# A change to a kernel

A Trainium2 kernel in Tile for eight cores. Each change is traced through the code before it is run; then its result is given, and at the end why.

## The inputs

From the reference program:

~~~python
kernel_name = 'mk_xattn_ffn_d1_seqx_r4_076a68'
~~~

The reference program's inputs, by name, type and shape, before any split over the cores:

~~~text
x: bfloat16 [4, 512, 1024]
ctx_4096: bfloat16 [4, 64, 1024]
L0_xattn_Wq: bfloat16 [1536, 1024]
L0_xattn_Wk: bfloat16 [384, 1024]
L0_xattn_Wv: bfloat16 [384, 1024]
L0_xattn_Wo: bfloat16 [1024, 1536]
L0_ffn_gate_w: bfloat16 [1024, 8]
L0_ffn_up_w: bfloat16 [1024, 2048]
L0_ffn_down_w: bfloat16 [2048, 1024]
L0_ffn_fc1_w: bfloat16 [1024, 512]
L0_ffn_fc2_w: bfloat16 [512, 1024]
L0_ffn_expert_w: bfloat16 [512, 512]
L0_ffn_ln_gamma: bfloat16 [1024]
L0_ffn_ln_beta: bfloat16 [1024]
~~~

## The kernel

This version passes the check below.

~~~python
from concourse import mybir
import concourse.bass as bass
from concourse.masks import make_identity
from concourse.replica_groups import get_cc_xor_peer_info
BF = mybir.dt.bfloat16
F32 = mybir.dt.float32
I32 = mybir.dt.int32
ALU = mybir.AluOpType
AF = mybir.ActivationFunctionType
POOL = mybir.EngineType.Pool
PE, SP = mybir.EngineType.PE, mybir.EngineType.SP
EPS = 1e-5
SCALE = 96.0 ** -0.5
ALL = [list(range(8))]
ARMS = 256
SAFE_LO, SAFE_HI = 1e-30, 1e30
def input_shard_spec():
    return {
        "x": (("core_a", "core_b"), "hbm", None),
        "ctx_4096": (("core_a", "core_b"), "hbm", None),
    }
def route(arm, xor):
    p = get_cc_xor_peer_info(arm.logical, xor, node_id_4=arm.node_id_4)
    return dict(pid=p.peer_pid, routing_id=p.peer_routing_id, dma_engine_mask=p.peer_dma_mask)
def kernel(tc, ins, outs):
    nc = tc.nc
    x, ctx = ins["x"], ins["ctx_4096"]
    Wq, Wk, Wv, Wo = (ins["L0_xattn_" + n] for n in ("Wq", "Wk", "Wv", "Wo"))
    gate_w, up_w, down_w, fc1_w, fc2_w, exp_w, gamma, beta = (
        ins["L0_ffn_" + n]
        for n in ("gate_w", "up_w", "down_w", "fc1_w", "fc2_w", "expert_w", "ln_gamma", "ln_beta")
    )
    out = outs[0]
    with (
        tc.sbuf_pool(name="w", bufs=1) as wp,
        tc.sbuf_pool(name="a", bufs=1) as ap,
        tc.sbuf_pool(name="t", bufs=2) as tp,
        tc.psum_pool(name="psb", bufs=2) as psb,
        tc.psum_pool(name="pss", bufs=4) as pss,
        tc.manual_schedule(engines={PE, SP}),
    ):
        wsrc = wp.tile([128, 512], BF, name="wsrc")
        nc.vector.memset(wsrc[:], 0.0)
        eps = wp.tile([128, 1], F32, name="eps")
        nc.vector.memset(eps[:], EPS)
        warm = pss.tile([128, 512], F32, name="sm")
        for _ in range(11):
            nc.tensor.matmul(warm[:], lhsT=wsrc[:, :128], rhs=wsrc[:], start=True, stop=True)
        wdst = wp.tile([128, 1], F32, name="wdst")
        nc.scalar.activation(wdst[:], eps[:], AF.Sqrt)
        xo = ap.tile([128, 2, 1024], BF, name="xo")
        for t in range(2):
            for n in range(2):
                cs = slice(n * 512, n * 512 + 512)
                (nc.sync if n == 0 else nc.scalar).dma_start(out=xo[:, t, cs], in_=x[0, t * 128 : t * 128 + 128, cs])
        hT = ap.tile([128, 8, 288], BF, name="hT")
        nc.sync.dma_start_transpose(out=hT[:, :, 256:288], in_=ctx[0])
        def load_T(w, rows, name, tag=None, width=None, cuts=()):
            n = w.shape[1] // 128
            full = wp.tile([128, width or n * rows], BF, name=name, tag=tag or name)
            t = full[:, : n * rows].rearrange("p (k r) -> p k r", r=rows)
            wfull[name] = full
            for a, b in zip((0,) + cuts, cuts + (rows,)):
                nc.sync.dma_start_transpose(out=t[:, :, a:b], in_=w[a:b, :])
                marks.append(t[0:1, 0, b - 1 : b])
            return t
        def load_N(w, name, pieces=1, tag=None):
            n = w.shape[0] // 128
            t = wp.tile([128, n, w.shape[1]], BF, name=name, tag=tag or name)
            for i in range(pieces):
                a, b = i * n // pieces, (i + 1) * n // pieces
                nc.sync.dma_start(out=t[:, a:b, :], in_=w[a * 128 : b * 128, :].rearrange("(k p) n -> p k n", p=128))
            return t
        wfull, marks = {}, []
        WkT = load_T(Wk, 384, "WkT")
        WvT = load_T(Wv, 384, "WvT")
        WqT = load_T(Wq, 1536, "WqT", tag="bigA", width=16384, cuts=(384, 768))
        ident = wp.tile([128, 128], BF, name="ident")
        make_identity(nc, ident[:])
        onef = wp.tile([128, 1], F32, name="onef")
        nc.vector.memset(onef[:], 1.0)
        ones = wp.tile([128, 128], BF, name="ones")
        nc.gpsimd.memset(ones[:], 1.0)
        V = nc.vector
        def rsqrt(var, r):
            nc.scalar.activation(r, var, AF.Sqrt, bias=eps[:, 0:1])
            V.reciprocal(r, r)
        def ln_stats(srcs):
            st = tp.tile([128, len(srcs), 6], F32, name="st")
            for i, s in enumerate(srcs):
                V.bn_stats(out=st[:, i, :], in_=s)
            mv = tp.tile([128, 2], F32, name="mv")
            V.bn_aggr(out=mv[:], in_=st[:].rearrange("p a b -> p (a b)"))
            r = tp.tile([128, 1], F32, name="r")
            rsqrt(mv[:, 1:2], r[:])
            return mv, r
        cnt = [0]
        def evac(o, i):
            cnt[0] += 1
            (nc.vector.tensor_copy if cnt[0] % 2 else nc.scalar.copy)(o, i)
        def ln(src):
            mv, r = ln_stats([src[:, :512], src[:, 512:]])
            xn = tp.tile([128, 1024], BF, name="xn")
            V.tensor_scalar(
                out=xn[:], in0=src, scalar1=mv[:, 0:1], scalar2=r[:, 0:1], op0=ALU.subtract, op1=ALU.mult
            )
            return xn
        def tr(xn, dst, cp=evac):
            for g in range(2):
                pt = pss.tile([128, 4, 128], BF, name="sm")
                for j in range(4):
                    nc.tensor.transpose(pt[:, j, :], xn[:, (4 * g + j) * 128 : (4 * g + j + 1) * 128], ident[:])
                cp(dst[:, 4 * g : 4 * g + 4, :], pt[:])
        for t in range(2):
            tr(ln(xo[:, t, :]), hT[:, :, t * 128 : (t + 1) * 128])
        PIECES = [(0, 0, 96, 0, 0), (0, 96, 32, 1, 0), (1, 0, 32, 1, 32), (1, 32, 32, 1, 64), (1, 64, 64, 2, 0),
                  (2, 0, 32, 2, 64), (2, 32, 32, 3, 0), (2, 64, 32, 3, 32), (2, 96, 32, 3, 64)]
        def proj96(WT, base, dst, n, w, dve):
            ps = pss.tile([128, 512], F32, name="sm")
            for k in range(8):
                nc.tensor.matmul(
                    ps[:, :n],
                    lhsT=WT[:, k, base + 128 * w : base + 128 * w + 128],
                    rhs=hT[:, k, 0:n],
                    start=(k == 0),
                    stop=(k == 7),
                )
            for tl, p0, c, h, d0 in PIECES:
                if tl == w:
                    (nc.vector.tensor_copy if h in dve else nc.scalar.copy)(dst[d0 : d0 + c, h, 0:n], ps[p0 : p0 + c, :n])
        kT = ap.tile([96, 4, 288], BF, name="kT")
        kO = ap.tile([96, 4, 288], BF, name="kO")
        vT = ap.tile([128, 2, 4, 97], BF, name="vT")
        vO = ap.tile([128, 2, 4, 97], BF, name="vO")
        vC = ap.tile([128, 4, 97], BF, name="vC")
        for w in range(3):
            proj96(WkT, 0, kT, 288, w, (0, 2))
        nc.gpsimd.memset(vT[:, :, :, 96:97], 1.0)
        nc.gpsimd.memset(vC[:], 0.0)
        for g in range(4):
            lo = 32 * (g % 2)
            nc.gpsimd.memset(vC[lo : lo + 32, g, 96:97], 1.0)
        for t in range(2):
            ps = pss.tile([128, 512], F32, name="sm")
            for k in range(8):
                nc.tensor.matmul(
                    ps[:, :384], lhsT=hT[:, k, t * 128 : (t + 1) * 128], rhs=WvT[:, k, :], start=(k == 0), stop=(k == 7)
                )
            evac(vT[:, t, :, 0:96], ps[:, :384].rearrange("p (h d) -> p h d", d=96))
        ps = pss.tile([128, 512], F32, name="sm")
        for k in range(8):
            for g in range(4):
                nc.tensor.matmul(
                    ps[32 * g : 32 * g + 32, :96],
                    lhsT=hT[:, k, 256:288],
                    rhs=WvT[:, k, 96 * g : 96 * g + 96],
                    start=(k == 0),
                    stop=(k == 7),
                    tile_position=(0, 32 * g),
                )
        for g in range(4):
            lo = 32 * (g % 2)
            evac(vC[lo : lo + 32, g, 0:96], ps[32 * g : 32 * g + 32, :96])
        nc.scalar.activation(wdst[0:96, :], kT[:, 3, 0:1], AF.Exp)
        for m in marks:
            nc.gpsimd.tensor_copy(kO[0:1, 0, 0:1], m[0:1])
        with tc.collective(replica_groups=ALL, shared_outs=[kO[:], vO[:], vC[64:128]], sems=2, alternate_barrier_sems=True) as cc:
            for arm in tc.SwitchCoreId([POOL], n=ARMS):
                r = route(arm, 1)
                n = r["dma_engine_mask"].bit_count()
                cc.remote_dma(kO[:], kT[:], remote_sem=cc.sems[0], **r)
                cc.remote_dma(vC[64:128], vC[0:64], remote_sem=cc.sems[1], **r)
                cc.remote_dma(vO[:], vT[:], remote_sem=cc.sems[1], **r)
                cc.wait_inc(cc.sems[0], n, acquire=[kO[:]])
                cc.wait_inc(cc.sems[1], 2 * n, acquire=[vO[:], vC[64:128]])
        wfull["WoT"] = wp.tile([128, 16384], BF, name="WoT", tag="bigB")
        WoT = wfull["WoT"][:, :12288].rearrange("p (k r) -> p k r", r=1024)
        nc.gpsimd.tensor_copy(WoT[0:1, 0, 0:1], kO[0:1, 0, 0:1])
        nc.gpsimd.tensor_copy(WoT[0:1, 0, 0:1], vO[0:1, 0, 0, 0:1])
        for a in (0, 512):
            nc.sync.dma_start_transpose(out=WoT[:, :, a : a + 512], in_=Wo[a : a + 512, :])
        nc.gpsimd.memset(wfull["WoT"][:, 12288:16384], 0.0)
        up = wp.tile([128, 8, 2048], BF, name="up")
        fc1 = wp.tile([128, 8, 512], BF, name="fc1")
        nc.sync.dma_start(out=fc1[:], in_=fc1_w[:, :].rearrange("(k p) n -> p k n", p=128))
        gw = load_N(gate_w, "gw")
        for i in range(2):
            nc.sync.dma_start(
                out=up[:, 4 * i : 4 * i + 4, :], in_=up_w[512 * i : 512 * i + 512, :].rearrange("(k p) n -> p k n", p=128)
            )
        ex = load_N(exp_w, "ex")
        fc2 = load_N(fc2_w, "fc2")
        gb = wp.tile([128, 2, 1024], BF, name="gb", tag="WvT")
        gam, bet = gb[:, 0, :], gb[:, 1, :]
        gs = {f: ap.tile([128, 1024 // f], BF, name="gs%d" % f) for f in (4,)}
        nc.sync.dma_start(out=gam, in_=gamma[:].unsqueeze(0).to_broadcast([128, 1024]))
        nc.sync.dma_start(out=bet, in_=beta[:].unsqueeze(0).to_broadcast([128, 1024]))
        for f, g in gs.items():
            n, w = 128 // f, 1024 // f
            for j in range(f):
                nc.sync.dma_start(
                    out=g[n * j : n * j + n, :], in_=gamma[w * j : w * j + w].unsqueeze(0).to_broadcast([n, w])
                )
        dn = load_N(down_w, "dn", 2, tag="bigA")
        qT = ap.tile([128, 16, 256], BF, name="qT")[0:96]
        oT = ap.tile([128, 12, 256], BF, name="oT")
        rcs = ap.tile([128, 32], F32, name="rcs")
        P, PT, OB = {}, {}, {}
        def Q(g, w):
            proj96(WqT, 384 * g, qT[:, 4 * g : 4 * g + 4, :], 256, w, ((0, 2), (0, 1, 2), range(4), range(4))[g])
        def S(g, t):
            if t % 2 == 0:
                P[g, t // 2] = tp.tile([128, 2, 1024], BF, name="P", bufs=6)
            src = kT if t < 2 else kO
            ps = psb.tile([128, 2, 512], F32, name="big")
            for j in range(2):
                nc.tensor.matmul(
                    ps[:, j, :],
                    lhsT=src[:, g, (t % 2) * 128 : (t % 2) * 128 + 128],
                    rhs=qT[:, 4 * g + 2 * j : 4 * g + 2 * j + 2, :],
                    start=True,
                    stop=True,
                )
            nc.scalar.activation(P[g, t // 2][:, t % 2, :], ps[:].rearrange("p a b -> p (a b)"), AF.Exp, scale=SCALE)
        def T(g0):
            pt = PT[g0] = PT[g0 + 1] = tp.tile([128, 1024], BF, name="pt")
            ps = psb.tile([128, 2, 512], F32, name="big")
            for j in range(2):
                for i in range(4):
                    g = g0 + i % 2
                    nc.tensor.matmul(
                        ps[32 * i : 32 * i + 32, j, :],
                        lhsT=(kT if i < 2 else kO)[:, g, 256:288],
                        rhs=qT[:, 4 * g + 2 * j : 4 * g + 2 * j + 2, :],
                        start=True,
                        stop=True,
                        tile_position=(0, 32 * i),
                    )
            nc.scalar.activation(pt[:], ps[:].rearrange("p a b -> p (a b)"), AF.Exp, scale=SCALE)
        def AV(g, q):
            ps = pss.tile([128, 512], F32, name="sm")
            for h in range(4):
                c0 = h * 256 + q * 128
                o = ps[:, h * 97 : h * 97 + 97]
                for t in range(4):
                    vv = (vT if t < 2 else vO)[:, t % 2, g, :]
                    nc.tensor.matmul(
                        o, lhsT=P[g, t // 2][:, t % 2, c0 : c0 + 128], rhs=vv, start=(t == 0), stop=False
                    )
                nc.tensor.matmul(o, lhsT=PT[g][:, c0 : c0 + 128], rhs=vC[:, g, :], start=False, stop=True)
            pv = ps[:, 0:388].rearrange("p (h d) -> p h d", d=97)
            rc = rcs[:, 8 * g + 4 * q : 8 * g + 4 * q + 4].unsqueeze(2)
            nc.vector.reciprocal(rc, pv[:, :, 96:97])
            ob = OB[g, q] = tp.tile([128, 384], BF, name="ob", bufs=3)
            nc.vector.tensor_tensor(
                out=ob[:].rearrange("p (h d) -> p h d", d=96),
                in0=pv[:, :, 0:96],
                in1=rc.to_broadcast([128, 4, 96]),
                op=ALU.mult,
            )
        def OT(g, q):
            pt2 = pss.tile([128, 3, 128], BF, name="sm")
            for j in range(3):
                nc.tensor.transpose(pt2[:, j, :], OB[g, q][:, 128 * j : 128 * j + 128], ident[:])
            V.tensor_copy(oT[:, 3 * g : 3 * g + 3, q * 128 : q * 128 + 128], pt2[:])
        Q(0, 0), Q(0, 1), Q(0, 2)
        Q(1, 0), Q(1, 1), S(0, 0), Q(1, 2), S(0, 1)
        Q(2, 0), Q(2, 1), S(1, 0), Q(2, 2), S(1, 1), Q(3, 0)
        T(0), S(0, 2), Q(3, 1), S(0, 3), Q(3, 2), S(1, 2), AV(0, 0), S(1, 3), AV(0, 1), OT(0, 0)
        S(2, 0), OT(0, 1), AV(1, 0), S(2, 1), S(2, 2), AV(1, 1), S(2, 3), OT(1, 0), T(2), OT(1, 1)
        S(3, 0), AV(2, 0), S(3, 1), AV(2, 1), S(3, 2), OT(2, 0), S(3, 3), OT(2, 1)
        okm = ap.tile([128, 2, 32], F32, name="okm")
        bad = ap.tile([1, 1], I32, name="bad")
        def guard():
            V.tensor_scalar(out=okm[:, 0, :], in0=rcs[:], scalar1=SAFE_LO, scalar2=None, op0=ALU.is_gt)
            V.scalar_tensor_tensor(
                out=okm[:, 1, :], in0=rcs[:], scalar=SAFE_HI, in1=okm[:, 0, :], op0=ALU.is_lt, op1=ALU.mult
            )
        def guard_sum():
            ps = pss.tile([128, 512], F32, name="sm")
            nc.tensor.matmul(ps[0:1, 0:32], lhsT=onef[:], rhs=okm[:, 1, :], start=True, stop=True)
            n = tp.tile([1, 1], F32, name="nok")
            V.tensor_reduce(out=n[:], in_=ps[0:1, 0:32], axis=mybir.AxisListType.X, op=ALU.add)
            V.tensor_scalar(out=bad[:], in0=n[:], scalar1=4095.5, scalar2=None, op0=ALU.is_lt)
        def flat(t):
            return t.rearrange("p a b -> p (a b)")
        def exact_attention():
            qf, kf, of = flat(qT[:]), flat(kT[:]), flat(kO[:])
            vf = [t.rearrange("p a b -> p (a b)") for t in (vT[:, 0], vT[:, 1], vC[:], vO[:, 0], vO[:, 1])]
            o4 = oT[:].rearrange("p (g j) c -> p g j c", j=3)
            with tc.For_i(0, 4, 2) as g0, tc.For_i(0, 256, 128) as q0:
                obs = [tp.tile([128, 384], BF, name="ob", bufs=3) for _ in range(2)]
                with tc.For_i(0, 4, 1) as h:
                    for par in range(2):
                        g = g0 + par
                        ps = [pss.tile([128, 512], F32, name="sm") for _ in range(2)]
                        ql = qf[:, bass.ds(g * 1024 + q0 + h * 256, 128)]
                        nc.tensor.matmul(ps[0][:, :288], lhsT=ql, rhs=kf[:, bass.ds(g * 288, 288)], start=True, stop=True)
                        nc.tensor.matmul(ps[1][:, :288], lhsT=ql, rhs=of[:, bass.ds(g * 288, 288)], start=True, stop=True)
                        mx = tp.tile([128, 3], F32, name="mx")
                        V.tensor_reduce(out=mx[:, 0:1], in_=ps[0][:, :288], axis=mybir.AxisListType.X, op=ALU.max)
                        V.tensor_reduce(out=mx[:, 1:2], in_=ps[1][:, :288], axis=mybir.AxisListType.X, op=ALU.max)
                        V.tensor_tensor(out=mx[:, 2:3], in0=mx[:, 0:1], in1=mx[:, 1:2], op=ALU.max)
                        V.tensor_scalar(out=mx[:, 2:3], in0=mx[:, 2:3], scalar1=-SCALE, scalar2=None, op0=ALU.mult)
                        pf = tp.tile([128, 2048], BF, name="pf", tag="P", bufs=6)
                        p, pT = pf[:, 0:640], pf[:, 640:1280].rearrange("p (t q) -> p t q", t=5)
                        c = 256 + 32 * par
                        V.memset(p[:, 256:384], 0.0)
                        for o, i in (
                            (p[:, 0:256], ps[0][:, :256]),
                            (p[:, c : c + 32], ps[0][:, 256:288]),
                            (p[:, c + 64 : c + 96], ps[1][:, 256:288]),
                            (p[:, 384:640], ps[1][:, :256]),
                        ):
                            nc.scalar.activation(o, i, AF.Exp, bias=mx[:, 2:3], scale=SCALE)
                        for t0, n in ((0, 3), (3, 2)):
                            pt = pss.tile([128, 4, 128], BF, name="sm")
                            for t in range(n):
                                nc.tensor.transpose(pt[:, t, :], p[:, (t0 + t) * 128 : (t0 + t + 1) * 128], ident[:])
                            V.tensor_copy(pT[:, t0 : t0 + n, :], pt[:, 0:n, :])
                        po = pss.tile([128, 512], F32, name="sm")
                        for t, v in enumerate(vf):
                            nc.tensor.matmul(
                                po[:, :97], lhsT=pT[:, t, :], rhs=v[:, bass.ds(g * 97, 97)], start=(t == 0), stop=(t == 4)
                            )
                        rc = tp.tile([128, 1], F32, name="rc1")
                        V.reciprocal(rc[:], po[:, 96:97])
                        V.tensor_scalar(
                            out=obs[par][:, bass.ds(h * 96, 96)],
                            in0=po[:, 0:96],
                            scalar1=rc[:, 0:1],
                            scalar2=None,
                            op0=ALU.mult,
                        )
                for par in range(2):
                    pt2 = pss.tile([128, 3, 128], BF, name="sm")
                    for j in range(3):
                        nc.tensor.transpose(pt2[:, j, :], obs[par][:, 128 * j : 128 * j + 128], ident[:])
                    V.tensor_copy(o4[:, bass.ds(g0 + par, 1), :, bass.ds(q0, 128)], pt2[:].unsqueeze(1))
        x1 = [tp.tile([128, 1024], F32, name="x1", tag="P", bufs=6) for _ in range(2)]
        nT = ap.tile([128, 8, 256], BF, name="nT", tag="hT")
        rwb = ap.tile([128, 256], F32, name="rwb")
        xn2 = [None, None]
        def wo(q, ps, n, cs):
            for c in cs:
                nc.tensor.matmul(
                    ps,
                    lhsT=oT[:, c, q * 128 : q * 128 + 128],
                    rhs=WoT[:, c, n * 512 : n * 512 + 512],
                    start=(c == 0),
                    stop=(c == 11),
                )
        st2 = [tp.tile([128, 2, 6], F32, name="st2") for _ in range(2)]
        def add_x(q, ps, n):
            cs = slice(n * 512, n * 512 + 512)
            V.tensor_tensor(out=x1[q][:, cs], in0=ps, in1=xo[:, q, cs], op=ALU.add)
            V.bn_stats(out=st2[q][:, n, :], in_=x1[q][:, cs])
        def ln2(q):
            mv = tp.tile([128, 2], F32, name="mv")
            V.bn_aggr(out=mv[:], in_=st2[q][:].rearrange("p a b -> p (a b)"))
            r = tp.tile([128, 1], F32, name="r")
            rsqrt(mv[:, 1:2], r[:])
            xn2[q] = tp.tile([128, 1024], BF, name="xn")
            V.tensor_scalar(
                out=xn2[q][:], in0=x1[q][:], scalar1=mv[:, 0:1], scalar2=r[:, 0:1], op0=ALU.subtract, op1=ALU.mult
            )
        def bank():
            return psb.tile([128, 2, 512], F32, name="big")[:, 0, :]
        pw = [bank(), bank()]
        wo(0, pw[0], 0, range(6))
        AV(3, 0), AV(3, 1)
        guard()
        wo(0, pw[0], 0, range(6, 9))
        wo(0, pw[1], 1, range(3))
        OT(3, 0)
        guard_sum()
        wo(0, pw[1], 1, range(3, 6))
        wo(0, pw[0], 0, range(9, 12))
        OT(3, 1)
        wo(0, pw[1], 1, range(6, 12))
        flag = nc.values_load(bad[:], min_val=0, max_val=1)
        with tc.If(flag == 1):
            exact_attention()
            for n in range(2):
                wo(0, pw[n], n, range(1))
            with tc.For_i(1, 11, 1) as c:
                for n in range(2):
                    nc.tensor.matmul(
                        pw[n],
                        lhsT=flat(oT[:])[:, bass.ds(c * 256, 128)],
                        rhs=flat(WoT)[:, bass.ds(c * 1024 + n * 512, 512)],
                        start=False,
                        stop=False,
                    )
            for n in range(2):
                wo(0, pw[n], n, range(11, 12))
        for n in range(2):
            add_x(0, pw[n], n)
        ln2(0)
        pw = [pss.tile([128, 512], F32, name="sm")[:] for _ in range(2)]
        for c in range(0, 9, 3):
            for n in range(2):
                wo(1, pw[n], n, range(c, c + 3))
        tr(xn2[0], nT[:, :, 0:128])
        for n in range(2):
            wo(1, pw[n], n, range(9, 12))
        for n in range(2):
            add_x(1, pw[n], n)
        ln2(1)
        ev = wfull["WoT"]
        GROUPS = [(0, 1), (128, 4), (160, 4), (192, 4), (224, 4)]
        sizes = [8192 // f for _, f in GROUPS]
        evs = [
            ev[:, sum(sizes[:i]) : sum(sizes[: i + 1])].rearrange("p (s c) -> p s c", s=8) for i in range(5)
        ]
        xe = wp.tile([128, 2, 4, 256], BF, name="xe", tag="WkT")
        xl, eo = xe[:, 0], xe[:, 1]
        xbc = ap.tile([128, 2048], BF, name="xbc", tag="qT")
        res = [xbc[:, sum(sizes[:i]) // 8 : sum(sizes[: i + 1]) // 8] for i in range(5)]
        pms, msk = {}, {}
        for f in (4,):
            n = 128 // f
            pms[f] = ap.tile([128, 128], F32, name="pm%d" % f)
            msk[f] = ap.tile([128, f, 6], F32, name="msk%d" % f)
            nc.gpsimd.memset(msk[f][:], 0.0)
            for i in range(f):
                nc.gpsimd.memset(msk[f][n * i : n * i + n, i, :], 1.0)
                for j in range(f):
                    nc.gpsimd.tensor_copy(
                        pms[f][n * i : n * i + n, n * j : n * j + n], ident[n * i : n * i + n, n * i : n * i + n]
                    )
        def residual(i):
            r0, f = GROUPS[i]
            n, w, t, p = 128 // f, 1024 // f, r0 // 128, r0 % 128
            for j in range(f):
                nc.gpsimd.tensor_tensor(
                    out=res[i][n * j : n * j + n, :],
                    in0=x1[t][p : p + n, w * j : w * j + w],
                    in1=bet[p : p + n, w * j : w * j + w],
                    op=ALU.add,
                )
        def gate(q):
            rows = slice(q * 128, q * 128 + 128)
            ps = pss.tile([128, 512], F32, name="sm")
            for k in range(8):
                nc.tensor.matmul(ps[:, :8], lhsT=nT[:, k, rows], rhs=gw[:, k, :], start=(k == 0), stop=(k == 7))
            m8 = tp.tile([128, 8], F32, name="m8")
            V.max(out=m8[:], in_=ps[:, :8])
            rw = tp.tile([128, 1], F32, name="rw")
            V.tensor_tensor(out=rw[:], in0=m8[:, 0:1], in1=m8[:, 1:2], op=ALU.add)
            dg = tp.tile([128, 2, 128], BF, name="dg")
            V.tensor_scalar(out=dg[:, 0, :], in0=ident[:], scalar1=rw[:, 0:1], scalar2=None, op0=ALU.mult)
            V.scalar_tensor_tensor(
                out=dg[:, 1, :], in0=ident[:], scalar=rw[:, 0:1], in1=dg[:, 0, :], op0=ALU.mult, op1=ALU.subtract
            )
            return dg
        def lat1(q):
            rows = slice(q * 128, q * 128 + 128)
            ps = pss.tile([128, 4, 128], F32, name="sm")
            for m in range(4):
                for k in range(8):
                    nc.tensor.matmul(
                        ps[:, m, :],
                        lhsT=fc1[:, k, m * 128 : m * 128 + 128],
                        rhs=nT[:, k, rows],
                        start=(k == 0),
                        stop=(k == 7),
                    )
            nc.scalar.copy(xl[:, :, rows], ps[:])
        def lat2(q, dg):
            rows = slice(q * 128, q * 128 + 128)
            ps2 = pss.tile([128, 512], F32, name="sm")
            for j in range(2):
                nc.tensor.matmul(ps2[:, :128], lhsT=ones[:], rhs=dg[:, j, :], start=(j == 0), stop=(j == 1))
            nc.scalar.copy(rwb[:, rows], ps2[:, :128])
            ps = pss.tile([128, 4, 128], F32, name="sm")
            for m in range(4):
                for k in range(4):
                    nc.tensor.matmul(
                        ps[:, m, :],
                        lhsT=ex[:, k, m * 128 : m * 128 + 128],
                        rhs=xl[:, k, rows],
                        start=(k == 0),
                        stop=(k == 3),
                    )
            V.tensor_tensor(
                out=eo[:, :, rows],
                in0=ps[:],
                in1=rwb[:, rows].unsqueeze(1).to_broadcast([128, 4, 128]),
                op=ALU.mult,
            )
        def upj(q, h, i4):
            rows = slice(q * 128, q * 128 + 128)
            ps = pss.tile([128, 4, 128], F32, name="sm")
            for i in range(4):
                for k in range(8):
                    nc.tensor.matmul(
                        ps[:, i, :],
                        lhsT=up[:, k, (4 * i4 + i) * 128 : (4 * i4 + i + 1) * 128],
                        rhs=nT[:, k, rows],
                        start=(k == 0),
                        stop=(k == 7),
                    )
            r = tp.tile([128, 4, 128], BF, name="relu")
            nc.scalar.activation(r[:], ps[:], AF.Relu)
            V.tensor_tensor(out=h[:, 4 * i4 : 4 * i4 + 4, :], in0=r[:], in1=r[:], op=ALU.mult)
        def out_rows(i, hook=None):
            r0, f = GROUPS[i]
            n, w, t, p = 128 // f, 1024 // f, r0 // 128, r0 % 128
            halves = 2 if f == 1 else 1
            w2 = 512 if f == 1 else w
            st = tp.tile([128, 2, 6], F32, name="st")
            pp = []
            for b in range(halves):
                ps = pss.tile([128, 512], F32, name="sm")
                for m in range(20):
                    if m == 10 and hook:
                        hook()
                    l, wt = (eo[:, m, r0 : r0 + n], fc2[:, m, :]) if m < 4 else (h[t][:, m - 4, p : p + n], dn[:, m - 4, :])
                    for j in range(f):
                        nc.tensor.matmul(
                            ps[n * j : n * j + n, :w2],
                            lhsT=l,
                            rhs=wt[:, (b + j) * w2 : (b + j + 1) * w2],
                            start=(m == 0),
                            stop=(m == 19),
                            **({"tile_position": (0, n * j)} if f == 4 else {}),
                        )
                V.bn_stats(out=st[:, b, :], in_=ps[:, :w2])
                pp.append(ps)
            return st, pp, w2
        def finish(i, st, pp, w2):
            f = GROUPS[i][1]
            mv = tp.tile([128, 2], F32, name="mv")
            if f == 1:
                gm = gam
                V.bn_aggr(out=mv[:], in_=st[:].rearrange("p a b -> p (a b)"))
            else:
                gm = gs[f]
                sm = tp.tile([128, f, 6], F32, name="sm%d" % f)
                V.tensor_tensor(out=sm[:], in0=msk[f][:], in1=st[:, 0:1, :].to_broadcast([128, f, 6]), op=ALU.mult)
                pc = pss.tile([128, 512], F32, name="sm")
                nc.tensor.matmul(
                    pc[:, 0 : 6 * f], lhsT=pms[f][:], rhs=sm[:].rearrange("p a b -> p (a b)"), start=True, stop=True
                )
                V.bn_aggr(out=mv[:], in_=pc[:, 0 : 6 * f])
            mean, var = mv[:, 0:1], mv[:, 1:2]
            r = tp.tile([128, 1], F32, name="r")
            t1 = []
            for b, ps in enumerate(pp):
                z = tp.tile([128, 512], BF, name="z")
                V.scalar_tensor_tensor(
                    out=z[:, :w2], in0=ps[:, :w2], scalar=mean, in1=gm[:, b * w2 : b * w2 + w2], op0=ALU.subtract, op1=ALU.mult
                )
                t1.append(z)
            rsqrt(var, r[:])
            for b, z in enumerate(t1):
                cs = slice(b * w2, b * w2 + w2)
                V.scalar_tensor_tensor(
                    out=evs[i][:, 0, cs], in0=z[:, :w2], scalar=r[:, 0:1], in1=res[i][:, cs], op0=ALU.mult, op1=ALU.add
                )
        def send(cc):
            for arm in tc.SwitchCoreId([POOL], n=ARMS):
                rank = arm.logical % 8
                if rank:
                    for i, view in enumerate(evs):
                        cc.remote_dma(view[:, rank, :], view[:, 0, :], remote_sem=cc.sems[i], **route(arm, rank))
        def receive(cc, i):
            for arm in tc.SwitchCoreId([POOL], n=ARMS):
                if arm.logical % 8 == 0:
                    if i == 0:
                        cc.wait_entry_barrier(synchronizes=[ev[:]])
                    total = sum(route(arm, s)["dma_engine_mask"].bit_count() for s in range(1, 8))
                    cc.wait_inc(cc.sems[i], total, acquire=[evs[i][:, 1:8, :]])
        dst = out[:, :, :].rearrange("b (hh r) c -> r (b hh) c", hh=2)
        def store(i):
            r0, f = GROUPS[i]
            n, w = 128 // f, 1024 // f
            for j in range(f):
                nc.sync.dma_start(out=dst[r0 : r0 + n, :, w * j : w * j + w], in_=evs[i][n * j : n * j + n])
        h = [tp.tile([128, 16, 128], BF, name="h", tag="P", bufs=6) for _ in range(2)]
        residual(0)
        for i in range(1, 5):
            residual(i)
        with tc.collective(replica_groups=ALL, shared_outs=[ev[:]], sems=5, alternate_barrier_sems=True) as cc:
            dg = gate(0)
            lat1(0), upj(0, h[0], 0), upj(0, h[0], 1)
            tr(xn2[1], nT[:, :, 128:256])
            lat2(0, dg)
            upj(0, h[0], 2), upj(0, h[0], 3)
            dg = gate(1)
            lat1(1)
            y = out_rows(0)
            upj(1, h[1], 0)
            finish(0, *y)
            receive(cc, 0), store(0)
            lat2(1, dg)
            for i4 in range(1, 4):
                upj(1, h[1], i4)
            def close(i):
                finish(i, *y[i])
                receive(cc, i), store(i)
            y = {1: out_rows(1)}
            for i in range(2, 5):
                y[i] = out_rows(i, lambda: close(i - 1))
            close(4)
            send(cc)
~~~

## The check

Each version is built for the chip and then run in the instruction-level simulator with its race detector on. The run must end, and the outputs must be finite and agree with the reference within bounds. A version can fail by a data race, a semaphore race, a deadlock, NaN or inf, wrong values, a read of memory that it has not written, or a refusal by the build. The simulator fills memory that was never written with NaN and refuses most reads of bytes that still belong to an earlier tile. Tile gives a tile its slot at its first write; tiles of one tag take their slots in the order in which the code first writes them, while other ready work may be reordered; a deadlock over slots is found when the kernel is built.

## Change 1, to the kernel above

~~~diff
--- before.py
+++ after.py
@@ -267,7 +267,7 @@
         Q(1, 0), Q(1, 1), S(0, 0), Q(1, 2), S(0, 1)
         Q(2, 0), Q(2, 1), S(1, 0), Q(2, 2), S(1, 1), Q(3, 0)
         T(0), S(0, 2), Q(3, 1), S(0, 3), Q(3, 2), S(1, 2), AV(0, 0), S(1, 3), AV(0, 1), OT(0, 0)
-        S(2, 0), OT(0, 1), AV(1, 0), S(2, 1), S(2, 2), AV(1, 1), S(2, 3), OT(1, 0), T(2), OT(1, 1)
+        S(2, 0), AV(1, 0), OT(0, 1), S(2, 1), S(2, 2), AV(1, 1), S(2, 3), OT(1, 0), T(2), OT(1, 1)
         S(3, 0), AV(2, 0), S(3, 1), AV(2, 1), S(3, 2), OT(2, 0), S(3, 3), OT(2, 1)
         okm = ap.tile([128, 2, 32], F32, name="okm")
         bad = ap.tile([1, 1], I32, name="bad")
@@ -293,7 +293,8 @@
                 with tc.For_i(0, 4, 1) as h:
                     for par in range(2):
                         g = g0 + par
-                        ps = [pss.tile([128, 512], F32, name="sm") for _ in range(2)]
+                        big = psb.tile([128, 2, 512], F32, name="big")
+                        ps = [big[:, 0, :], big[:, 1, :]]
                         ql = qf[:, bass.ds(g * 1024 + q0 + h * 256, 128)]
                         nc.tensor.matmul(ps[0][:, :288], lhsT=ql, rhs=kf[:, bass.ds(g * 288, 288)], start=True, stop=True)
                         nc.tensor.matmul(ps[1][:, :288], lhsT=ql, rhs=of[:, bass.ds(g * 288, 288)], start=True, stop=True)
@@ -313,12 +314,11 @@
                             (p[:, 384:640], ps[1][:, :256]),
                         ):
                             nc.scalar.activation(o, i, AF.Exp, bias=mx[:, 2:3], scale=SCALE)
-                        for t0, n in ((0, 3), (3, 2)):
-                            pt = pss.tile([128, 4, 128], BF, name="sm")
-                            for t in range(n):
-                                nc.tensor.transpose(pt[:, t, :], p[:, (t0 + t) * 128 : (t0 + t + 1) * 128], ident[:])
-                            V.tensor_copy(pT[:, t0 : t0 + n, :], pt[:, 0:n, :])
                         po = pss.tile([128, 512], F32, name="sm")
+                        pt = po[:, 128:448].bitcast(BF).rearrange("p (t q) -> p t q", q=128)
+                        for t in range(5):
+                            nc.tensor.transpose(pt[:, t, :], p[:, t * 128 : (t + 1) * 128], ident[:])
+                        V.tensor_copy(pT[:], pt)
                         for t, v in enumerate(vf):
                             nc.tensor.matmul(
                                 po[:, :97], lhsT=pT[:, t, :], rhs=v[:, bass.ds(g * 97, 97)], start=(t == 0), stop=(t == 4)
@@ -333,10 +333,11 @@
                             op0=ALU.mult,
                         )
                 for par in range(2):
-                    pt2 = pss.tile([128, 3, 128], BF, name="sm")
+                    big = psb.tile([128, 2, 512], F32, name="big")
+                    pt2 = big[:, 0, 0:192].bitcast(BF).rearrange("p (t q) -> p t q", q=128)
                     for j in range(3):
                         nc.tensor.transpose(pt2[:, j, :], obs[par][:, 128 * j : 128 * j + 128], ident[:])
-                    V.tensor_copy(o4[:, bass.ds(g0 + par, 1), :, bass.ds(q0, 128)], pt2[:].unsqueeze(1))
+                    V.tensor_copy(o4[:, bass.ds(g0 + par, 1), :, bass.ds(q0, 128)], pt2.unsqueeze(1))
         x1 = [tp.tile([128, 1024], F32, name="x1", tag="P", bufs=6) for _ in range(2)]
         nT = ap.tile([128, 8, 256], BF, name="nT", tag="hT")
         rwb = ap.tile([128, 256], F32, name="rwb")
@@ -366,7 +367,7 @@
             )
         def bank():
             return psb.tile([128, 2, 512], F32, name="big")[:, 0, :]
-        pw = [bank(), bank()]
+        pw = [pss.tile([128, 512], F32, name="sm")[:] for _ in range(2)]
         wo(0, pw[0], 0, range(6))
         AV(3, 0), AV(3, 1)
         guard()
@@ -397,7 +398,7 @@
         for n in range(2):
             add_x(0, pw[n], n)
         ln2(0)
-        pw = [pss.tile([128, 512], F32, name="sm")[:] for _ in range(2)]
+        pw = [bank(), bank()]
         for c in range(0, 9, 3):
             for n in range(2):
                 wo(1, pw[n], n, range(c, c + 3))
~~~

### Trace

1. The diff, hunk by hunk.
 - a) PE order: `AV(1, 0)` now precedes `OT(0, 1)`. Touches tags "sm" and "ob".
 - b) `exact_attention` scores: two "sm" tiles become the two banks of one "big" tile.
 - c) Probability transposes: the two separate `pt` tiles become one bf16 view of `po[:, 128:448]`, with one copy to `pT`.
 - d) Final transposes of `obs`: an "sm" tile becomes `big[:, 0, 0:192]` viewed as bf16.
 - e) First `pw` pair: from "big" to "sm".
 - f) Second `pw` pair: from "sm" to `bank()`, i.e. "big".

2. PSUM space. "big" is [128, 2, 512] F32 = 4 KiB with 2 slots, so 4 banks. "sm" is at most 2 KiB with 4 slots, so 4 banks. The total of 8 banks is unchanged, and no SBUF tile is added. Closed.

3. Hunk a. Does `AV(1, 0)` find its inputs? It reads `P[1,0]`, `P[1,1]`, `PT[1]`, `vT`, `vO` and `vC`. `S(1, 0)` to `S(1, 3)` and `T(0)` (which sets `PT[0]` and `PT[1]`) all come earlier on PE.
 "ob" has 3 slots. `AV(0,0)`, `AV(0,1)` and `AV(1,0)` take the three, so the third waits for nothing. The fourth, `AV(1, 1)`, needs a freed slot; `OT(0, 0)` has already been issued and frees one.
 "sm": `AV(0,0)`, `AV(0,1)`, `OT(0,0)`, `AV(1,0)` is at most four live tiles. `OT(0, 1)` then needs one released: the slot of `AV(0,0)` goes free after its VectorE `tensor_tensor`, which depends on no later PE instruction. There is no cycle.

4. Hunk e, slots. Live tiles in first-write order: `pw[0]` at `wo(0, pw[0], 0, range(6))`, then `AV(3,0)`, `AV(3,1)`, then `pw[1]` at `wo(0, pw[1], 1, range(3))`. That is four of four. Before that, `OT(2,0)` and `OT(2,1)` are released by `V.tensor_copy(oT[...], pt2[:])`, which waits only on transposes already issued.
 `OT(3, 0)` is the fifth. It needs a slot while both `pw` are held. Is there a cycle? `AV(3,0)` is released by its reciprocal and `tensor_tensor` into `OB[3,0]`. The "ob" slot for that write is the seventh, following (1,1), whose `OT(1, 1)` is already issued. So the release does not depend on `OT(3, 0)`.
 `guard_sum` takes the slot of `AV(3,1)` or `OT(3,0)`. Its matmul reads `okm`, from `guard()`, which reads `rcs` written by reciprocals already able to run. `OT(3, 1)` takes another freed slot.
 A strictly rotating ring would hand `OT(3, 0)` the slot of `pw[0]`, which is not finished. Slots are, however, taken from a pool of free ones, so a slot other than the held one serves. Closed.

5. Hunk e, accumulation. Does another group clear bits of `pw`? The Trainium skill's PSUM page says a `first_mm` clears the whole 2 KiB bank on the quadrants written. Each `pw` is a full [128, 512] F32 tile, so one whole bank with no sharer. `wo` opens at `c == 0` and closes at `c == 11`. For `pw[0]` the ranges are 0–5, 6–8, 9–11; for `pw[1]` they are 0–2, 3–5, 6–11. Each chunk occurs once.
 Chunks 9–11 read `oT[:, 9:12, 0:128]`, written by `OT(3, 0)`, which precedes both uses. `OT(3, 1)` writes columns 128–255, which only `wo(1, ...)` reads.

6. Hunk e inside the `If`. `wo(0, pw[n], n, range(1))` restarts both groups, the loop adds chunks 1 to 10, and the last call adds 11. The `pw` tiles stay live through `add_x(0, pw[n], n)`. So inside the branch "sm" has two free slots and "big" has two.

7. Hunk b. In each trip `big` is one slot. Matmuls write `ps[0][:, :288]` and `ps[1][:, :288]`, 1152 bytes each, each inside its own bank, both with start and stop. VectorE reduces each; ScalarE reads `ps[0][:, :256]`, `[:, 256:288]` and the same of `ps[1]`, all within the 288 written columns.
 Can ScalarE and VectorE meet in one bank? The exps take `bias=mx[:, 2:3]`, produced from both reduces, so they come after them. PE writing bank 1 while VectorE reads bank 0 touches different banks.
 For `par` 0 and 1, two "big" slots are used; the next trip of `h` reuses them after the exps. The last S and T tiles of tag "big" are released by ScalarE exps whose results feed AV matmuls that precede the branch. Closed.

8. Hunk c, extents. Columns 128:448 are 320 fp32 words, bytes 512 to 1792 of the bank; as bf16 that is 640 = 5 × 128, matching `"p (t q) -> p t q", q=128`. Transpose `t` writes bf16 elements 128t to 128t+127: t=0 at byte 512, t=2 at 1024, t=4 at 1536 to 1792. Output dtype equals input dtype, since `p` is BF, as transposes need. Runs are even in length and 4-byte aligned, so the pairing of slots that the skill's PSUM page describes leaves each element at its own address.
 Source `p[:, 0:640]` is fully written: 0–255, the memset of 256–383 overlaid by two 32-column pieces, and 384–639. Destination `pT` is [128, 5, 128], equal to `pt`.

9. Hunk c, sharing the bank. `po[:, :97]` lies in bytes 0 to 388, disjoint from `pt`. Could the first AV matmul's start hurt unread transposed data? It clears bits, not data, and it reads `pT[:, 0, :]`, written by the single `V.tensor_copy(pT[:], pt)`. Hence every PV matmul comes after that VectorE read, which also rules out a bank collision between them. The copy in turn waits for all five transposes through `pt`. The transposes never accumulate, and the PV group's five matmuls run without any transpose into that bank between them. `po[:, 96:97]` and `po[:, 0:96]` are written before VectorE reads them.
 VectorE has one PSUM input in the copy and writes SBUF: legal. "sm" slots needed: one per `par`, two available. `pT` shares tile `pf` with `p` but at columns 640–1279, disjoint from the source.

10. Hunk d. 192 fp32 words = 384 bf16 = 3 × 128, bytes 0 to 768. Three transposes, then a copy of [128, 1, 3, 128] into `o4[:, ds(1), :, ds(128)]`, the same shape as before. `big[:, 1, :]` is never written and never read. Two "big" tiles for `par` 0 and 1 fit in two slots, the loop over `h` having ended.
 Is the bitcast of a sliced view accepted? Both slices are contiguous in the last dimension with a whole number of words; the Trainium skill does not say more, and the printed lines contain no other `bitcast`. This leaves a small doubt.

11. Hunk f. `bank()` gives `[:, 0, :]`, one whole bank, for `wo(1, ...)`. After the branch no other "big" tile is made, so both slots stay with `pw` until `add_x(1, ...)`. `tr(xn2[0], ...)` now has "sm" with the first `pw` pair released by `add_x(0, ...)`; `xn2[0]` follows that work anyway. Nothing waits back on the second `pw`.

12. Weighing. No semaphore, collective or SBUF tile is altered. The riskiest new access is the bf16 view inside `po`, closed by `V.tensor_copy(pT[:], pt)` standing between the transposes and the first matmul that reads `pT`. The tightest allocation is "sm" with both `pw` held, closed by AV tiles being released without help from later PE work. Forecast: it passes, with the view's acceptance by the builder as the remaining doubt.

Verdict before the run: it passes the check (chance of passing: 88 in 100).

### Result

The version passed the check.

## Why change 1 passed

A near version deadlocked:

~~~text
concourse.bass_interp.DeadlockException: Deadlock detected!
Tile sm_2187 (needed by I-2149, BassTileLoopBlock from kernel.py::291) is waiting for a slot of tag 'sm' (without tag= or offset=, a tile's tag is its name) of pool 'pss' (bufs=4); only 2 of that tag's slots are held (by sm_2043, sm_2044), but this control-flow block can't start until as many are free as its body uses.
If the tiles on a line above must be live at the same time, raise bufs= for their tag or give some of them another tag.
Core 0 deadlocked waiting for tile slot sm_2187 (space=PSUM, bytes=262144, tag=Some("sm_pss_107")) in instruction I-2149
[cut]
~~~

From that version to this one:

~~~diff
--- before.py
+++ after.py
@@ -294,5 +294,6 @@
                     for par in range(2):
                         g = g0 + par
-                        ps = [pss.tile([128, 512], F32, name="sm") for _ in range(2)]
+                        big = psb.tile([128, 2, 512], F32, name="big")
+                        ps = [big[:, 0, :], big[:, 1, :]]
                         ql = qf[:, bass.ds(g * 1024 + q0 + h * 256, 128)]
                         nc.tensor.matmul(ps[0][:, :288], lhsT=ql, rhs=kf[:, bass.ds(g * 288, 288)], start=True, stop=True)
@@ -314,10 +315,9 @@
                         ):
                             nc.scalar.activation(o, i, AF.Exp, bias=mx[:, 2:3], scale=SCALE)
-                        for t0, n in ((0, 3), (3, 2)):
-                            pt = pss.tile([128, 4, 128], BF, name="sm")
-                            for t in range(n):
-                                nc.tensor.transpose(pt[:, t, :], p[:, (t0 + t) * 128 : (t0 + t + 1) * 128], ident[:])
-                            V.tensor_copy(pT[:, t0 : t0 + n, :], pt[:, 0:n, :])
                         po = pss.tile([128, 512], F32, name="sm")
+                        pt = po[:, 128:448].bitcast(BF).rearrange("p (t q) -> p t q", q=128)
+                        for t in range(5):
+                            nc.tensor.transpose(pt[:, t, :], p[:, t * 128 : (t + 1) * 128], ident[:])
+                        V.tensor_copy(pT[:], pt)
                         for t, v in enumerate(vf):
                             nc.tensor.matmul(
@@ -334,8 +334,9 @@
                         )
                 for par in range(2):
-                    pt2 = pss.tile([128, 3, 128], BF, name="sm")
+                    big = psb.tile([128, 2, 512], F32, name="big")
+                    pt2 = big[:, 0, 0:192].bitcast(BF).rearrange("p (t q) -> p t q", q=128)
                     for j in range(3):
                         nc.tensor.transpose(pt2[:, j, :], obs[par][:, 128 * j : 128 * j + 128], ident[:])
-                    V.tensor_copy(o4[:, bass.ds(g0 + par, 1), :, bass.ds(q0, 128)], pt2[:].unsqueeze(1))
+                    V.tensor_copy(o4[:, bass.ds(g0 + par, 1), :, bass.ds(q0, 128)], pt2.unsqueeze(1))
         x1 = [tp.tile([128, 1024], F32, name="x1", tag="P", bufs=6) for _ in range(2)]
         nT = ap.tile([128, 8, 256], BF, name="nT", tag="hT")
~~~

The easiest place to break was the start of the loop in `exact_attention`, since `pw = [pss.tile([128, 512], F32, name="sm")[:] for _ in range(2)]` now keeps two of the four "sm" slots held across it. The deciding rule comes from the message, not from a skill page: a "control-flow block can't start until as many are free as its body uses".

In the near version the body wrote two `ps`, two `pt` and one `po` under "sm" for each `par`, and two `pt2` after the inner loop: twelve tiles in all. The need was likely all four slots. Two were held by `sm_2043` and `sm_2044`, likely the `pw` pair. That pair is given back only by `add_x(0, pw[n], n)`, after the branch, so the block never started.

Here the body's only "sm" tile is `po`, written once per `par`: two tiles for two free slots. The scores and `pt2` use "big", whose two slots are both free because `pw` left that tag. The transposes live in `po[:, 128:448]`, with `V.tensor_copy(pT[:], pt)` before any matmul that reads `pT`. In the earlier passing kernel the first pair came from `bank()`, which left all four "sm" slots to the body.

On a chip. No chip run of this version is shown, and a pass in the simulator leaves that open.

The trace in hindsight. The forecast was right. Steps 6 and 9 decided it: "'sm' has two free slots" and "one per `par`, two available" are the two counts that the near version's message turns on, with step 7 counting "big". The rule that a block needs all its slots before starting was not stated; the trace counted tile by tile. Step 10's open doubt, whether the bitcast of a sliced view is accepted, is settled: the version built. Step 4 rested on an allocator that takes any free slot, which agrees with the pool description and the pass. Whether the simulator entered the `flag == 1` branch is not shown, so the values computed there count as not run.

To carry over. When tiles that stay live across a Tile `If` or `For_i` move to another tag, count that tag's slots that other tiles use anywhere in the block's body against those left free at its start, even if the branch may never be taken.
